# A change to a kernel

A Trainium2 kernel in raw Bass. Each change is traced through the code before it is run; then its result is given, and at the end why.

## The inputs

From the reference program:

~~~python
kernel_name = 'mk_gnn_preln_d1_gnn_r8_b2c915'
_drawn_inputs = setup_inputs
def setup_inputs(seed: int=0):
    np.random.seed(seed)
    _w = jnp.asarray
    def _rec_inputs():
        import jax
        import jax.numpy as jnp
        _gk = jax.random.key(seed)
        x = -0.000202 + 1 * jax.random.normal(jax.random.fold_in(_gk, 1), (6250, 128), jnp.float32)
        src = jax.random.randint(jax.random.fold_in(_gk, 2), (100000,), 0, 6250, jnp.int32)
        dst = jax.random.randint(jax.random.fold_in(_gk, 3), (100000,), 0, 6250, jnp.int32)
        _o = jnp.argsort(dst, stable=True)
        src = src[_o]
        dst = dst[_o]
        edge_attr_128 = 9.41057e-06 + 1 * jax.random.normal(jax.random.fold_in(_gk, 11), (100000, 128), jnp.float32)
        return (x, src, dst, edge_attr_128)
    x, src, dst, edge_attr_128 = _rec_inputs()
    def _L0_gnn_setup():
        import jax, jax.numpy as jnp
        import numpy as np
        ALPHA = 0.2
        N_NODES = 6250
        N_EDGES = 200000
        IN_F = 128
        OUT_F = 128
        key = jax.random.key(seed)
        k1, k2, k3, k4, k5 = jax.random.split(key, 5)
        x = jax.random.normal(k1, (N_NODES, IN_F), dtype=jnp.float32)
        edge = jax.random.randint(k2, (2, N_EDGES), 0, N_NODES, dtype=jnp.int64)
        edge_embed = jax.random.normal(k3, (N_EDGES, OUT_F), dtype=jnp.float32)
        a = jax.random.normal(k4, (OUT_F, IN_F + OUT_F), dtype=jnp.float32) * (1.414 * np.sqrt(2.0 / (OUT_F + IN_F + OUT_F)))
        a_2 = jax.random.normal(k5, (1, OUT_F), dtype=jnp.float32) * (1.414 * np.sqrt(2.0 / (1 + OUT_F)))
        return {'x': x, 'edge': edge, 'edge_embed': edge_embed, 'a': a, 'a_2': a_2}
    _L0_gnn_all = _L0_gnn_setup()
    _L0_gnn_in = {k: v for k, v in _L0_gnn_all.items() if k in ('a', 'a_2')}
    del _L0_gnn_all
    return {'x': x, 'src': src, 'dst': dst, 'edge_attr_128': edge_attr_128, 'L0_gnn_a': _L0_gnn_in['a'], 'L0_gnn_a_2': _L0_gnn_in['a_2']}
def setup_inputs(seed=0):
    import zlib
    import numpy as np
    out = dict(_drawn_inputs(seed))
    spreads = {}
    factors = {}
    for name, (base, spread) in spreads.items():
        noise = np.random.default_rng([zlib.crc32(name.encode()), seed]).standard_normal(out[name].shape)
        drawn = base * np.exp(spread * noise) if base else spread * noise
        out[name] = jnp.asarray(drawn.astype(out[name].dtype))
    for name, factor in factors.items():
        out[name] = (out[name] * factor).astype(out[name].dtype)
    return out
~~~

## The kernel

This version passes the check below. Parts that the changes do not touch are left out, as marked.

~~~python
from contextlib import ExitStack
import numpy as np
import concourse.bass as bass
from concourse import mybir
ALU = mybir.AluOpType
ACT = mybir.ActivationFunctionType
F32 = mybir.dt.float32
BF16 = mybir.dt.bfloat16
I16 = mybir.dt.int16
I32 = mybir.dt.int32
U32 = mybir.dt.uint32
AX_X = mybir.AxisListType.X
ENGINE = mybir.EngineType
P = 128
NODES, EDGES, FEAT = 6250, 100000, 128
EPS = 1e-5
SLOPE = 0.2
TINY = 1e-12
WINDOWS = -(-NODES // P)
BUCKETS = WINDOWS + 1
LAST_ROWS = NODES - (WINDOWS - 1) * P
COLS = EDGES // P
TAIL = EDGES - COLS * P
GT = 8
RG = 7
RT = GT * RG
ROUNDS = -(-(COLS + 1) // RT)
TILES = ROUNDS * RT
GROUPS = ROUNDS * RG
LAST_FULL = COLS - (GROUPS - 1) * GT
CHUNKS = [2, 4, 4, 3, 1]
assert sum(CHUNKS) == ROUNDS and RT >= BUCKETS - 1
FIRST = [sum(CHUNKS[:c]) for c in range(len(CHUNKS))]
STEP_ROUND = [FIRST[c] + c for c in range(len(CHUNKS))]
STEP_ROUNDS = ROUNDS + len(CHUNKS)
STEPS = STEP_ROUNDS * RG
MAXT = max(CHUNKS) * RT
SLOTS = 2 * RG
ROW = FEAT + 4
PROB, PLACE = FEAT, FEAT + 1
SPAN = 9
BB = 5
ADD_LAG = 2
BACKS = RG
PER_BANK = 3
DVE_HOTS = 4
NO_CHECK = "the table's entries are clamped on chip"
FETCH = 5
AHEAD = 3
PLACE_BUFS = 4
BLOCKS = -(-TILES // P)
PLAN = [
# ... lines 53 to 59 left out
SORTING = ("count", "rank")
def fed_by(entry):
    what, *at = entry
    if what == "feed":
        return at[0], at[1]
    if what == "pairs" and at[4]:
        return at[3], (at[2] - at[1]) * at[4]
    return None
def late_lookups():
    late, sorted_since, last = set(), False, None
    for entry in PLAN:
        if entry[0] in SORTING:
            sorted_since = True
        groups = fed_by(entry)
        if groups:
            if sorted_since and last is not None:
                late.add(groups[0])
            sorted_since, last = False, groups
    return late
LATE = late_lookups()
def stretches(c, r0, r1, g0):
    cuts = {r0, r1} | {r for r in (r1 - 1, CHUNKS[c]) if r0 < r < r1}
    if (c == 0 and r0 == 0) or g0 in LATE:
        cuts.add(r0 + 1)
    cuts = sorted(cuts)
    return list(zip(cuts, cuts[1:]))
def run_feeds(engine, g0, n, feed_group):
    lo, hi = g0 + (g0 in LATE), g0 + n - 1
    if lo > g0 and n > 1:
        feed_group(g0)
    if hi - lo > 1:
        with engine.Fori(lo, hi) as g:
            feed_group(g)
    elif hi > lo:
        feed_group(lo)
    feed_group(hi)
def run_pairs(engine, c, r0, r1, g0, per, step, feed_group):
    after = {(j + 1) * RG // per - 1: j for j in range(per)}
    for lo, hi in stretches(c, r0, r1, g0):
        def body(r):
            for k in range(RG):
                step(c, r, k)
                if k in after:
                    feed_group(g0 - per * r0 + per * r + after[k])
# ... lines 104 to 108 left out
def hot_buffer(k):
    return 2 if k == RG - 1 else k % 2
def gnn_kernel(nc, x, src, edge_attr, a, a_2, out):
    ctx = ExitStack()
    with ctx:
        def sb(name, shape, dt):
            return ctx.enter_context(nc.sbuf_tensor(name, shape, dt))
        def sem(name):
            return ctx.enter_context(nc.semaphore(name))
        ordered = nc.dram_tensor("ordered_rows", [STEPS * GT * P, ROW], F32, kind="Internal").ap()
        self_part = nc.dram_tensor("self_part", [P, WINDOWS * ROW], F32, kind="Internal").ap()
        places = nc.dram_tensor("places", [TILES, P], BF16, kind="Internal").ap()
# ... lines 121 to 124 left out
        hots = sb("hots", [P, 3 * GT, P], F32)
        place_rows = sb("place_rows", [P, PLACE_BUFS, GT * P], BF16)
        place_hot = sb("place_hot", [P, GT * P], BF16)
        window_hot = sb("window_hot", [P, GT, BUCKETS], BF16)
        score_parts = sb("score_parts", [P, 3, BUCKETS], BF16)
# ... lines 130 to 146 left out
        zeros = sb("zeros", [1, PER_BANK * (FEAT + 1)], BF16)
        lane = sb("lane", [P, 1], F32)
        bucket_no = sb("bucket_no", [P, BUCKETS], F32)
        bucket_no_bf = sb("bucket_no_bf", [P, BUCKETS], BF16)
# ... lines 151 to 167 left out
        pair_no = sb("pair_no", [P, MAXT + RT], I16)
        psum_set = sb("psum_set", [65, MAXT + RT + GT], I16)
        hot = sb("hot", [P, BUCKETS * MAXT], BF16)
        count = sb("count", [P, BUCKETS * MAXT], BF16)
        picked = sb("picked", [P, BB * MAXT], F32)
        assert BUCKETS % BB == 0 and RT < MAXT
        rank_i, part_a, part_b, part_c = (picked[:, n * MAXT:(n + 1) * MAXT].bitcast(I32) for n in range(4))
        row_win, row_since, row_wrap = (picked[0:65, n * (MAXT + RT):(n + 1) * (MAXT + RT)] for n in range(3))
        started = count[0:BUCKETS, 0:MAXT + RT]
        a_sb = hots[:, 14:16, :].rearrange("p c f -> p (c f)")
        a2_row = hots[0:1, 16, :]
        ones_row = hots[0:1, 17, :]
        a2_wide = hots[:, 18, :]
        place_bf = hots[:, 0:RG, :].bitcast(BF16).rearrange("p c f -> p (c f)")[:, 0:TILES]
        placeT = hots[:, 20:24, :].bitcast(BF16).rearrange("p c f -> p (c f)")[:, 0:BLOCKS * P]
        stats = feed[:, (SLOTS * GT - 3) * ROW:(SLOTS * GT - 3) * ROW + 6 * WINDOWS]
        psum = ctx.enter_context(nc.psum_tensor("psum", [P, 8 * 512], F32))
        psum_sets = psum[:, 0:6 * 512].rearrange("p (s b f) -> p s b f", s=2, b=3)
        SCORES = 6
        SUMS, SHIFTS, BEFORE, FIRST_TILE = 0, 400, 450, 504
        CONSTS, EDGE_W, NUMBERS, LANES, ZERO = 7, 0, FEAT, 192, 192 + P
        assert FEAT + BUCKETS <= LANES
        assert SUMS + MAXT + RT <= SHIFTS and BEFORE + BUCKETS < FIRST_TILE < 512
        def ranks(c, lo, n, rows=P):
            return bank(7 if c == 0 else SCORES, lo, n, rows)
        def bank(b, lo, n, rows=P):
            return psum[0:rows, b * 512 + lo:b * 512 + lo + n]
        names = """x_loaded a_loaded src_loaded pool_set released landed fed vec hots_done ends_done shift_done picks_done picks_added
            bases_done first_done started_done pairs_done table_done place_made placeT_done placeT_copied place_stored
            weights_step weights_copied consts_done stats_done mean_done var_done std_done rstd_done centred_done
            centredT_done centredT_copied self_done self_copied self_saved parts_done acc_zero
            edge_dots place_hot_done window_hot_done chosen_done zed_done node_scores leaky_done prob_done tagged
            dve_hot apart_done act_hot step_done rest_zero acc_done inv_done scaled_done scaledT_done scaledT_copied
            out_ready self_added result_done final_loaded stored""".split()
        (x_loaded, a_loaded, src_loaded, pool_set, released, landed, fed, vec, hots_done, ends_done, shift_done, picks_done, picks_added,
         bases_done, first_done, started_done, pairs_done, table_done, place_made, placeT_done, placeT_copied, place_stored,
         weights_step, weights_copied, consts_done, stats_done, mean_done, var_done, std_done, rstd_done, centred_done,
         centredT_done, centredT_copied, self_done, self_copied, self_saved, parts_done, acc_zero,
         edge_dots, place_hot_done, window_hot_done, chosen_done, zed_done, node_scores, leaky_done, prob_done, tagged,
         dve_hot, apart_done, act_hot, step_done, rest_zero, acc_done, inv_done, scaled_done, scaledT_done, scaledT_copied,
         out_ready, self_added, result_done, final_loaded, stored) = (sem(n) for n in names)
        load_sem = [sem(f"load{k}") for k in range(RG)]
        place_sem = [sem(f"place{k}") for k in range(RG)]
        filled = [sem(f"filled{c}") for c in range(len(CHUNKS))]
        scattered = [sem(f"scattered{k}") for k in range(RG)]
        back_sem = [sem(f"back{k}") for k in range(RG)]
        feed_g = feed[:, :].rearrange("p (g r) -> p g r", r=GT * ROW)
        back_g = back[:, :].rearrange("p (g r) -> p g r", r=GT * ROW)
        edge_cols = edge_attr[0:COLS * P, :].rearrange("(p t) f -> p t f", t=COLS)
        ordered_g = ordered.rearrange("(g p u) r -> g p (u r)", p=P, u=GT)
        acc_w = acc[:, :].rearrange("p (w r) -> p w r", r=ROW)
        fin_x = feed[:, WINDOWS * ROW:2 * WINDOWS * ROW].rearrange("p (w r) -> p w r", r=ROW)
        stage = hots[:, 0:RG, :]
        stageT = hots[:, RG:2 * RG, :]
        def x_windows(dst):
            whole = x[0:(WINDOWS - 1) * P, :].rearrange("(w p) f -> p w f", p=P)
            return ((dst[:, 0:WINDOWS - 1, 0:FEAT], whole),
                    (dst[0:LAST_ROWS, WINDOWS - 1, 0:FEAT], x[(WINDOWS - 1) * P:NODES, :]))
        PRODUCT, ADD = 32, 64
        LAST_WIN, LAST_OUT = (BUCKETS - 1) * ROW, 5 * 512 + (PER_BANK - 1) * (FEAT + 1)
        def load_values(engine, S, what, n, most):
            _, vals = nc.values_load_multi_w_load_instructions(
                table[what:what + 1, bass.ds(S * GT, n)], engines=[engine],
                min_val=0, max_val=most, skip_runtime_bounds_check_because=NO_CHECK)
            return [nc.s_assert_within(v, 0, most, skip_runtime_bounds_check_because=NO_CHECK) for v in vals]
        def step_no(c, r, k):
            return (STEP_ROUND[c] + r) * RG + k
        def row_tags(slot):
            return feed_g[:, bass.ds(slot, 1), :].rearrange("p g (u r) -> p (g u) r", r=ROW)
        FILL_AHEAD = 7
        for c in range(1, len(CHUNKS)):
            for r in range(FIRST[c], FIRST[c] + CHUNKS[c]):
                assert r >= ROUNDS - 2 or r + FILL_AHEAD >= STEP_ROUND[c] + CHUNKS[c] + 1
        block = ctx.enter_context(nc.Block())
        @block.sync
        def _(sp):
            def load(g, slot, k):
                sp.dma_start(row_tags(slot)[:, :, 0:FEAT], edge_cols[:, bass.ds(g * GT, GT), :])\
                  .then_inc(load_sem[k], 16)
            def load_places(g, k):
                rows = places[bass.ds(g * GT, GT), :].rearrange("(a t) p -> a (t p)", a=1)
                sp.dma_start(place_rows[:, bass.ds(g % PLACE_BUFS, 1), :].rearrange("p a n -> p (a n)"),
                             rows.to_broadcast([P, GT * P])).then_inc(place_sem[k], 16)
            sp.dma_start(src_row[:, 0:COLS], src[0:COLS * P].rearrange("(p t) -> p t", t=COLS)).then_inc(src_loaded, 16)
            sp.wait_ge(pool_set, 1)
# ... lines 253 to 258 left out
            def fill(r, c):
                sp.dma_start(ordered_g[bass.ds(r * RG, RG), :, :].rearrange("g p r -> p g r"),
                             empty[:, :, :].to_broadcast([P, RG, GT * ROW])).then_inc(filled[c], 16)
            fill_chunk = [c for c in range(len(CHUNKS)) for _ in range(CHUNKS[c] + 1)]
# ... lines 263 to 276 left out
            def pass_on(r, k, first, last=False):
                g = r * RG + k
                sp.wait_ge(load_sem[k], 16 * (r + 1))
                sp.wait_ge(place_sem[k], 16 * (r + 1))
                sp.sem_inc(landed, 1)
                if last and k + AHEAD >= RG:
                    return
                if not first or k + AHEAD >= PLACE_BUFS:
                    sp.wait_ge(place_hot_done, g + AHEAD - PLACE_BUFS + 1)
                load_places(g + AHEAD, (k + AHEAD) % RG)
            fills = CHUNKS[0] + 1
# ... lines 288 to 301 left out
            def later_round(r, c):
                fill(r + FILL_AHEAD, c)
                for k in range(RG):
                    pass_on(r, k, False)
                    sp.wait_ge(scattered[k], 16 * GT * r)
                    load((r + 1) * RG + k, ((r + 1) % 2) * RG + k, k)
# ... lines 308 to 346 left out
        def _(pool):
# ... lines 348 to 353 left out
            pool.iota(bucket_no_bf[:, :], [[1, BUCKETS]], base=0, channel_multiplier=0,
                      allow_small_or_imprecise_dtypes=True).then_inc(pool_set, 1)
            pool.iota(lane[:, :], [[1, 1]], base=0, channel_multiplier=1,
                      allow_small_or_imprecise_dtypes=True).then_inc(pool_set, 1)
            pool.memset(below[:, :], 1.0).then_inc(pool_set, 1)
# ... lines 359 to 385 left out
            def scatter_round(r, parity):
                for k in range(RG):
                    slot = parity * RG + k
                    pool.wait_ge(fed, r * RG + k + 1)
                    if not isinstance(r, int) or r > 0:
                        pool.wait_ge(scattered[k], r * (16 * GT))
                    pool.sem_inc(released, 1)
                    for u in range(GT):
                        n = slot * GT + u
                        pool.indirect_dma_start(
                            out=ordered, out_offset=bass.IndirectOffsetOnAxis(ap=dest[:, n:n + 1], axis=0),
                            in_=feed[:, n * ROW:(n + 1) * ROW], in_offset=None,
                        ).then_inc(scattered[k], 16)
            for c in range(len(CHUNKS)):
                pool.wait_ge(filled[c], 16 * (CHUNKS[c] + 1))
                lo, hi = FIRST[c], FIRST[c] + CHUNKS[c]
                if c == 0 or hi - lo < 3:
                    for r in range(lo, hi):
                        scatter_round(r, r % 2)
# ... lines 405 to 413 left out
        def _(act):
# ... lines 415 to 427 left out
            def constants():
                act.wait_ge(table_done, 1)
                act.wait_ge(pool_set, 26)
                act.copy(bank(CONSTS, EDGE_W, FEAT), edge_w[:, :]).then_inc(consts_done, 1)
                act.copy(bank(CONSTS, NUMBERS, BUCKETS), bucket_no[:, :]).then_inc(consts_done, 1)
                act.copy(bank(CONSTS, LANES, P), lanes[:, :]).then_inc(consts_done, 1)
                act.copy(bank(CONSTS, ZERO, 1), score_parts[:, 0, 0:1]).then_inc(consts_done, 1)
            def nodes():
                act.wait_ge(var_done, 1)
                act.activation(rstd[:, :], moments[:, :, 1], ACT.Sqrt, bias=eps_col[:, :]).then_inc(std_done, 1)
                act.wait_ge(rstd_done, 1)
                with act.Fori(0, WINDOWS // RG) as i:
                    for k in range(RG):
                        w = RG * i + k
                        act.activation(stage[:, k, :], acc[:, bass.ds(w * ROW, FEAT)], ACT.Relu,
                                       bias=moments[:, bass.ds(w, 1), 0:1].rearrange("p w m -> p (w m)"))\
                           .then_inc(centred_done, 1)
                    for k in range(RG):
                        act.wait_ge(centredT_done, RG * i + k + 1)
                        act.copy(stageT[:, k, :], bank(k, 0, P)).then_inc(centredT_copied, 1)
                    for k in range(RG):
                        w = RG * i + k
                        act.wait_ge(self_done, w + 1)
                        act.activation(acc[:, bass.ds(w * ROW, FEAT + 1)], bank(k, P, FEAT + 1), ACT.Copy,
                                       scale=rstd[:, bass.ds(w, 1)]).then_inc(self_copied, 1)
                act.wait_ge(self_copied, WINDOWS)
                act.dma_start(self_part, acc[:, 0:WINDOWS * ROW]).then_inc(self_saved, 16)
            def scale_rows(g):
                tags = row_tags(g % SLOTS)
                act.wait_ge(leaky_done, g + 1)
                act.activation(tags[:, :, PROB], leaky[:, bass.ds(g % 2, 1), :].rearrange("p a t -> p (a t)"),
                               ACT.Exp, scale=-1.0).then_inc(prob_done, 1)
                act.activation(tags[:, :, PLACE], place16[:, bass.ds(g * GT, GT)], ACT.Copy).then_inc(tagged, 1)
                act.activation(dest[:, bass.ds((g % SLOTS) * GT, GT)], src_row[:, bass.ds(g * GT, GT)], ACT.Copy)
                act.wait_ge(prob_done, g + 1)
                for u in range(GT):
                    emb = tags[:, u, 0:FEAT]
                    last = act.activation(emb, emb, ACT.Copy, scale=tags[:, u, PROB:PROB + 1])
                last.then_inc(fed, 1)
            def feed_group(g):
                if not isinstance(g, int) or (g > 0 and g not in LATE):
                    scale_rows(g - 1)
                if isinstance(g, int) and (g == GROUPS - 1 or g + 1 in LATE):
                    scale_rows(g)
            def read_back(S, k):
                act.dma_start(back_g[:, k:k + 1, :],
                              ordered_g[bass.ds(S, 1), :, :].rearrange("g p r -> p g r")).then_inc(back_sem[k], 16)
            def start_chunk(c):
                if c > 0:
                    act.wait_ge(step_done, STEP_ROUND[c] * RG - RG + FETCH)
                for q in range(RG):
                    act.wait_ge(scattered[q], 16 * GT * (FIRST[c] + CHUNKS[c]))
                for q in range(FETCH):
                    read_back(STEP_ROUND[c] * RG + q, q)
            def step(c, r, k):
                S = step_no(c, r, k)
                if not isinstance(S, int) or S >= 2:
                    act.wait_ge(step_done, S - 1)
                if k + FETCH < RG:
                    read_back(S + FETCH, k + FETCH)
                elif not isinstance(r, int) or r < CHUNKS[c]:
                    read_back(S + FETCH, k + FETCH - RG)
                act.wait_ge(back_sem[k], 16 * (STEP_ROUND[c] + r + 1))
                if isinstance(S, int) and S == 0:
                    act.wait_ge(pool_set, 26)
                    act.wait_ge(self_saved, 16)
                if not isinstance(S, int) or S > 0:
                    act.wait_ge(act_hot, S)
                tags = back_g[:, k, :].rearrange("p (u r) -> p u r", r=ROW)
                for u in range(DVE_HOTS, GT):
                    v = u - DVE_HOTS
                    act.activation(apart[:, v * P:(v + 1) * P], lanes[:, :], ACT.Abs, bias=tags[:, u, PLACE:PLACE + 1],
                                   scale=-1.0).then_inc(apart_done, 1)
                act.wait_ge(apart_done, (S + 1) * (GT - DVE_HOTS))
                u0 = hot_buffer(k) * GT
                act.activation(hots[:, u0 + DVE_HOTS:u0 + GT, :].rearrange("p u n -> p (u n)"), apart[:, :], ACT.Relu,
                               bias=1.0, scale=-1.0).then_inc(act_hot, 1)
            for what, *at in PLAN:
                if what == "stats":
                    nodes()
                    constants()
                elif what == "feed":
                    run_feeds(act, *at, feed_group)
                elif what == "pairs":
                    if at[1] == 0:
                        start_chunk(at[0])
                    run_pairs(act, *at, step, feed_group)
            act.wait_ge(inv_done, 1)
            with act.Fori(0, WINDOWS // RG) as i:
                for k in range(RG):
                    w = RG * i + k
                    act.activation(stage[:, k, :], acc[:, bass.ds(w * ROW, FEAT)], ACT.Copy,
                                   scale=inv[:, bass.ds(w, 1)]).then_inc(scaled_done, 1)
                for k in range(RG):
                    act.wait_ge(scaledT_done, RG * i + k + 1)
                    act.copy(stageT[:, k, :], bank(k, 0, P)).then_inc(scaledT_copied, 1)
        @block.tensor
        def _(pe):
            pe.wait_ge(pool_set, 21)
            pe.wait_ge(place_made, 1)
            for b in range(BLOCKS):
                n = min(P, TILES - b * P)
                pe.matmul(bank(b, 0, P, n), place_bf[:, b * P:b * P + n], ident_bf[:, :], start=True, stop=True)\
                  .then_inc(placeT_done, 1)
            pe.wait_ge(a_loaded, 32)
            pe.wait_ge(placeT_copied, BLOCKS)
            pe.transpose(bank(SCORES, 128, P), a_sb[:, 0:FEAT], ident[:, :])
            pe.transpose(bank(SCORES, 256, P), a_sb[:, FEAT:2 * FEAT], ident[:, :])
            pe.matmul(bank(SCORES, 384, P), a2_row, ones_row, start=True, stop=True).then_inc(weights_step, 1)
            pe.wait_ge(weights_copied, 3)
            pe.matmul(bank(SCORES, 0, 1), a_sb[:, 0:FEAT], a2_wide[:, 0:1], start=True, stop=True)
            pe.matmul(bank(SCORES, P, P), a2_wide, a_sb[:, FEAT:2 * FEAT], start=True, stop=True)\
              .then_inc(weights_step, 1)
            def rank_sums(c):
                pe.wait_ge(ends_done, c + 1)
                pe.matmul(ranks(c, SHIFTS, BUCKETS), below[:, :], ends[:, 1:BUCKETS + 1], start=True, stop=False)
                pe.matmul(ranks(c, SHIFTS, BUCKETS), above[:, :], ends[:, 0:BUCKETS], start=False, stop=True)
                pe.matmul(ranks(c, BEFORE, BUCKETS + 1), ones_bf[:, :], ends[:, :], start=True, stop=True)\
                  .then_inc(shift_done, 1)
            def first_tiles(c):
                pe.wait_ge(bases_done, c + 1)
                pe.matmul(ranks(c, FIRST_TILE, 1, BUCKETS), tiles_before[0:1, :], ident[0:1, 0:1], start=True, stop=True)\
                  .then_inc(first_done, 1)
            def pick_sums(c, i):
                tiles = CHUNKS[c] * RT
                first = isinstance(i, int) and i == 0
                for k in range(BB):
                    pe.wait_ge(picks_done, c * BUCKETS + i * BB + k + 1)
                    pe.matmul(ranks(c, SUMS, tiles), ident[:, :], picked[:, k * tiles:(k + 1) * tiles],
                              start=first and k == 0, stop=k == BB - 1, skip_group_check=True)\
                      .then_inc(picks_added, 1)
            def table_sums(c):
                npairs = CHUNKS[c] * RT + RT
                pe.wait_ge(started_done, c + 1)
                pe.matmul(ranks(c, SUMS, npairs, 65), ones_bf[0:BUCKETS, 0:65], started[:, 0:npairs],
                          start=True, stop=True).then_inc(pairs_done, 1)
            def products(i):
                for k in range(RG):
                    pe.wait_ge(centred_done, RG * i + k + 1)
                    pe.transpose(bank(k, 0, P), stage[:, k, :], ident[:, :]).then_inc(centredT_done, 1)
                for k in range(RG):
                    pe.wait_ge(centredT_copied, RG * i + k + 1)
                    pe.matmul(bank(k, P, FEAT + 1), stageT[:, k, :], A1w[:, :], start=True, stop=True)\
                      .then_inc(self_done, 1)
            def look_up(g):
                pe.wait_ge(place_hot_done, g + 1)
                for u in range(GT):
                    for part in range(3):
                        last = pe.matmul(bank(SCORES, u * BUCKETS, BUCKETS), place_hot[:, u * P:(u + 1) * P],
                                         score_parts[:, part, :], start=part == 0, stop=part == 2)
                last.then_inc(node_scores, 1)
            def feed_group(g):
                if not isinstance(g, int) or (g < GROUPS - 1 and g + 1 not in LATE):
                    look_up(g + 1)
            ahead = {}
            def step(c, r, k):
                S = step_no(c, r, k)
                outs = ahead.pop(k) if k > 0 else load_values(ENGINE.PE, S, PRODUCT, GT, LAST_OUT)
                if not isinstance(S, int) or S >= 2:
                    pe.wait_ge(acc_done, S - 1)
                if isinstance(S, int) and S == 0:
                    pe.wait_ge(rest_zero, 1)
                pe.matmul(psum_sets[:, bass.ds(S % 2, 1), 0, 0:PER_BANK * (FEAT + 1)], zeros[:, 0:P], zeros[:, :],
                          start=True, stop=False, skip_group_check=True)
                for u in range(GT):
                    if u == 0:
                        pe.wait_ge(dve_hot, S + 1)
                    if u == DVE_HOTS:
                        pe.wait_ge(act_hot, S + 1)
                    if u == GT // 2:
                        if k + 1 < RG:
                            ahead[k + 1] = load_values(ENGINE.PE, step_no(c, r, k + 1), PRODUCT, GT, LAST_OUT)
                    n = (k * GT + u) * ROW
                    last = pe.matmul(psum[:, bass.ds(outs[u], FEAT + 1)], hots[:, hot_buffer(k) * GT + u, :],
                                     back[:, n:n + FEAT + 1], start=False, stop=u == GT - 1,
                                     skip_group_check=True)
                last.then_inc(step_done, 1)
            sorted_c = None
            for what, *at in PLAN:
                groups = fed_by((what, *at))
                if groups and groups[0] in LATE:
                    if sorted_c is not None:
                        pe.wait_ge(table_done, sorted_c + 1)
                    look_up(groups[0])
# ... lines 612 to 638 left out
                elif what == "pairs":
                    if at[1] == 0:
                        pe.wait_ge(table_done, at[0] + 1)
                    run_pairs(pe, *at, step, feed_group)
            pe.wait_ge(acc_done, STEPS)
            def last_products(i):
                for k in range(RG):
                    pe.wait_ge(scaled_done, RG * i + k + 1)
                    if not isinstance(i, int) or i > 0:
                        pe.wait_ge(result_done, RG * (i - 1) + k + 1)
                    pe.transpose(bank(k, 0, P), stage[:, k, :], ident[:, :]).then_inc(scaledT_done, 1)
                for k in range(RG):
                    pe.wait_ge(scaledT_copied, RG * i + k + 1)
                    pe.matmul(bank(k, P, P), stageT[:, k, :], A2T[:, :], start=True, stop=True).then_inc(out_ready, 1)
            last_products(0)
# ... lines 654 to 656 left out
        def _(dve):
            made = [0]
            def done(ins):
                made[0] += 1
                ins.then_inc(vec, 1)
                dve.wait_ge(vec, made[0])
            dve.wait_ge(src_loaded, 32)
            dve.wait_ge(pool_set, 22)
            tmp = picked[:, 0:TILES].bitcast(I32)
            done(dve.tensor_scalar(tmp, src_row[:, :], 7, None, ALU.arith_shift_right))
            done(dve.tensor_copy(bucket[:, :], tmp))
            done(dve.tensor_scalar(tmp, src_row[:, :], P - 1, None, ALU.bitwise_and))
            dve.tensor_copy(place_bf, tmp).then_inc(place_made, 1)
            dve.tensor_copy(place16[:, :], tmp).then_inc(vec, 1)
# ... lines 671 to 673 left out
            def count_chunk(c):
# ... lines 675 to 680 left out
                dve.tensor_tensor(hot[:, 0:flat].rearrange("p (b t) -> p b t", t=tiles),
                                  bucket[:, t0:t0 + tiles].rearrange("p (a t) -> p a t", a=1).to_broadcast(shape),
                                  numbers.rearrange("p (b a) -> p b a", a=1).to_broadcast(shape),
                                  ALU.is_equal).then_inc(hots_done, 1)
                dve.wait_ge(hots_done, c + 1)
                done(dve.tensor_tensor_scan(count[:, 0:flat], hot[:, 0:flat], none, 0.0, ALU.add, ALU.max))
                by_bucket = count[:, 0:flat].rearrange("p (b t) -> p b t", t=tiles)
                dve.tensor_copy(ends[:, 1:BUCKETS + 1], by_bucket[:, :, tiles - 1]).then_inc(ends_done, 1)
            def rank_chunk(c):
# ... lines 690 to 693 left out
                done(dve.scalar_tensor_tensor(out=window_tiles_i[:, :], in0=before[:, 1:], scalar=float(P - 1),
                                              in1=rows_before[:, 0:BUCKETS], op0=ALU.add, op1=ALU.subtract))
                done(dve.tensor_scalar(window_tiles_i[:, :], window_tiles_i[:, :], (P - 1).bit_length(), None,
                                       ALU.arith_shift_right))
                done(dve.tensor_scalar(window_tiles[:, :], window_tiles_i[:, :], 1.0, None, ALU.max))
                done(dve.tensor_tensor_scan(tiles_to[:, :], window_tiles[:, :], window_tiles[:, :], 0.0, ALU.add, ALU.max))
                done(dve.tensor_tensor(tiles_before[:, :], tiles_to[:, :], window_tiles[:, :], ALU.subtract))
# ... lines 701 to 727 left out
                done(dve.tensor_tensor(pa, pa, pc, ALU.bitwise_or))
                done(dve.tensor_scalar(src_row[:, t0:t0 + tiles], pa, float(STEP_ROUND[c] * RT * P), None, ALU.add))
                npairs = tiles + RT
                dve.tensor_scalar(started[:, 0:npairs], pair_no[0:BUCKETS, 0:npairs], first_tile[:, :], None, ALU.is_ge)\
                   .then_inc(started_done, 1)
                dve.wait_ge(pairs_done, c + 1)
                win, since, wrap = (v[:, 0:npairs] for v in (row_win, row_since, row_wrap))
                done(dve.tensor_scalar(win, ranks(c, SUMS, npairs, 65), -1.0, None, ALU.add))
                s0 = STEP_ROUND[c] * RG
                steps = win.rearrange("q (s n) -> q s n", n=GT)
# ... lines 738 to 740 left out
                done(dve.tensor_tensor(passed, steps, steps[:, :, 0:1].to_broadcast([65, npairs // GT, GT]), ALU.subtract))
                dve.tensor_scalar(adds[:, :, 0], steps[ADD:ADD + 1, :, 0], row, None, ALU.mult).then_inc(vec, 1)
                dve.tensor_scalar(adds[:, :, 1], passed[ADD:ADD + 1, :, GT - 1], row, None, ALU.mult).then_inc(vec, 1)
                dve.tensor_scalar(wrap, since, float(PER_BANK), float(512 - PER_BANK * wide), ALU.is_ge, ALU.mult)\
                   .then_inc(vec, 1)
# ... lines 746 to 755 left out
            def node_stats():
                dve.wait_ge(x_loaded, 32)
                dve.wait_ge(pool_set, 25)
                for w in range(WINDOWS):
                    dve.bn_stats(stats[:, w * 6:(w + 1) * 6], acc[:, w * ROW:w * ROW + FEAT]).then_inc(stats_done, 1)
                dve.wait_ge(stats_done, WINDOWS)
                both = stats.rearrange("p (w s) -> p w s", s=6)
                mean, var, half_gap = moments[:, :, 0], moments[:, :, 1], kept[:, :]
                dve.tensor_tensor(mean, both[:, :, 1], both[:, :, 4], ALU.add).then_inc(vec, 1)
                dve.tensor_tensor(half_gap, both[:, :, 1], both[:, :, 4], ALU.subtract).then_inc(vec, 1)
                dve.tensor_tensor(var, both[:, :, 2], both[:, :, 5], ALU.add).then_inc(vec, 1)
                made[0] += 3
                dve.wait_ge(vec, made[0])
                done(dve.tensor_scalar(mean, mean, -0.5, None, ALU.mult))
                done(dve.tensor_scalar(half_gap, half_gap, 0.5, None, ALU.mult))
                done(dve.tensor_tensor(half_gap, half_gap, half_gap, ALU.mult))
                dve.scalar_tensor_tensor(out=var, in0=var, scalar=1.0 / FEAT, in1=half_gap, op0=ALU.mult,
                                         op1=ALU.add).then_inc(var_done, 1)
                dve.wait_ge(std_done, 1)
                dve.reciprocal(rstd[:, :], rstd[:, :]).then_inc(rstd_done, 1)
            def nodes():
                dve.wait_ge(consts_done, 4)
                start_group(0)
                dve.wait_ge(self_copied, WINDOWS)
                full, rest = acc_w[:, 0:WINDOWS, FEAT], score_rest[:, 0:WINDOWS]
                done(dve.tensor_copy(score_parts[:, 0, 0:WINDOWS], full))
                done(dve.tensor_tensor(rest, full, score_parts[:, 0, 0:WINDOWS], ALU.subtract))
                done(dve.tensor_copy(score_parts[:, 1, 0:WINDOWS], rest))
                done(dve.tensor_tensor(rest, rest, score_parts[:, 1, 0:WINDOWS], ALU.subtract))
                dve.tensor_copy(score_parts[:, 2, 0:WINDOWS], rest).then_inc(parts_done, 1)
            def start_group(g):
                slot = g % SLOTS
                dve.wait_ge(landed, g + 1)
                dve.tensor_scalar(place_hot[:, :], place_rows[:, bass.ds(g % PLACE_BUFS, 1), :].rearrange("p a n -> p (a n)"),
                                  lane[:, :], None, ALU.is_equal).then_inc(place_hot_done, 1)
                shape = [P, GT, BUCKETS]
                dve.tensor_tensor(window_hot[:, :, :],
                                  bank(CONSTS, NUMBERS, BUCKETS).rearrange("p (a w) -> p a w", a=1).to_broadcast(shape),
                                  bucket[:, bass.ds(g * GT, GT)].rearrange("p (t a) -> p t a", a=1).to_broadcast(shape),
                                  ALU.is_equal).then_inc(window_hot_done, 1)
                for u in range(GT):
                    dve.scalar_tensor_tensor(out=junk[:, u, :],
                                             in0=feed[:, bass.ds((slot * GT + u) * ROW, FEAT)],
                                             scalar=1.0, in1=bank(CONSTS, EDGE_W, FEAT), op0=ALU.mult, op1=ALU.mult,
                                             accum_out=chosen[:, u, BUCKETS:BUCKETS + 1]).then_inc(edge_dots, 1)
            def end_group(g):
                dve.wait_ge(node_scores, g + 1)
                dve.wait_ge(window_hot_done, g + 1)
                dve.tensor_tensor(chosen[:, :, 0:BUCKETS],
                                  bank(SCORES, 0, GT * BUCKETS).rearrange("p (t w) -> p t w", w=BUCKETS),
                                  window_hot[:, :, :], ALU.mult).then_inc(chosen_done, 1)
                dve.wait_ge(chosen_done, g + 1)
                dve.wait_ge(edge_dots, (g + 1) * GT)
                if not isinstance(g, int) or g > 0:
                    dve.wait_ge(leaky_done, g)
                dve.tensor_reduce(zed[:, :], chosen[:, :, :], axis=AX_X, op=ALU.add).then_inc(zed_done, 1)
                dve.wait_ge(zed_done, g + 1)
                if not isinstance(g, int) or g > 1:
                    dve.wait_ge(prob_done, g - 1)
                dve.scalar_tensor_tensor(out=leaky[:, bass.ds(g % 2, 1), :].rearrange("p a t -> p (a t)"),
                                         in0=zed[:, :], scalar=SLOPE, in1=zed[:, :],
                                         op0=ALU.mult, op1=ALU.max).then_inc(leaky_done, 1)
            def feed_group(g):
                end_group(g)
                if not isinstance(g, int) or g < GROUPS - 1:
                    start_group(g + 1)
            def add_step(S, first_win, others):
                sums = acc[:, bass.ds(first_win, SPAN * ROW)]\
                    .rearrange("p (b w r) -> p b w r", b=SPAN // PER_BANK, w=PER_BANK)[:, :, :, 0:FEAT + 1]
                new = psum_sets[:, bass.ds(S % 2, 1), :, 0:PER_BANK * (FEAT + 1)]\
                    .rearrange("p s b (w f) -> p (s b) w f", w=PER_BANK)
                def wait():
                    dve.wait_ge(step_done, S + 1)
                    if not isinstance(S, int) or S > 0:
                        dve.wait_ge(acc_done, S)
                with dve.If(others >= PER_BANK * ROW):
                    wait()
# ... lines 833 to 836 left out
                wait()
                dve.tensor_tensor(sums[:, 0], sums[:, 0], new[:, 0], ALU.add).then_inc(acc_done, 1)
            def step(c, r, k):
                S = step_no(c, r, k)
                lag = not isinstance(S, int) or S >= ADD_LAG
                if isinstance(S, int) and S == 0:
                    dve.wait_ge(self_saved, 16)
                    dve.memset(psum_sets[:, :, 1:, 0:PER_BANK * (FEAT + 1)], 0.0).then_inc(rest_zero, 1)
                    dve.memset(acc[:, :], 0.0).then_inc(acc_zero, 1)
                    dve.wait_ge(acc_zero, 1)
# ... lines 847 to 852 left out
                dve.tensor_tensor(hots[:, u0:u0 + DVE_HOTS, :],
                                  bank(CONSTS, LANES, P).rearrange("p (a n) -> p a n", a=1).to_broadcast(shape),
                                  tags[:, 0:DVE_HOTS, PLACE:PLACE + 1].to_broadcast(shape),
                                  ALU.is_equal).then_inc(dve_hot, 1)
            for what, *at in PLAN:
                if what == "count":
# ... lines 859 to 869 left out
            for S in range(STEPS - ADD_LAG, STEPS):
                first, others = load_values(ENGINE.DVE, S, ADD, 2, LAST_WIN)
                add_step(S, first, others)
            dve.wait_ge(acc_done, STEPS)
            total = acc_w[:, 0:WINDOWS, PROB]
            done(dve.tensor_scalar(denom[:, :], total, 0.0, TINY, ALU.is_equal, ALU.mult))
            done(dve.tensor_tensor(denom[:, :], denom[:, :], total, ALU.add))
            dve.reciprocal(inv[:, :], denom[:, :]).then_inc(inv_done, 1)
            dve.wait_ge(inv_done, 1)
            done(dve.tensor_tensor(kept[:, :], total, inv[:, :], ALU.mult))
            dve.wait_ge(final_loaded, 48)
            with dve.Fori(0, WINDOWS // RG) as i:
                for k in range(RG):
                    w = RG * i + k
                    xw = feed[:, bass.ds((WINDOWS + w) * ROW, FEAT)]
                    dve.scalar_tensor_tensor(out=xw, in0=feed[:, bass.ds(w * ROW, FEAT)],
                                             scalar=kept[:, bass.ds(w, 1)], in1=xw, op0=ALU.mult,
                                             op1=ALU.add).then_inc(self_added, 1)
                for k in range(RG):
                    w = RG * i + k
                    xw = feed[:, bass.ds((WINDOWS + w) * ROW, FEAT)]
                    dve.wait_ge(out_ready, w + 1)
                    dve.wait_ge(self_added, w + 1)
                    dve.tensor_tensor(xw, xw, bank(k, P, P), ALU.add).then_inc(result_done, 1)
_INS = [("x", F32), ("src", I32), ("edge_attr_128", F32), ("L0_gnn_a", F32), ("L0_gnn_a_2", F32)]
def kernel(x, src, dst, edge_attr_128, L0_gnn_a, L0_gnn_a_2):
# ... lines 896 to 900 left out
    for name, dt in _INS:
        arr = np.ascontiguousarray(given[name])
        arrays[f"in_{name}"] = arr
        args.append(nc.dram_tensor(f"in_{name}", arr.shape, dt, kind="ExternalInput").ap())
    args.append(nc.dram_tensor("out_0", (NODES, FEAT), F32, kind="ExternalOutput").ap())
# ... lines 906 to 909 left out
~~~

## The check

Each version is built for the chip and then run in the instruction-level simulator with its race detector on. The run must end, and the outputs must be finite and agree with the reference within bounds. A version can fail by a data race, a semaphore race, a deadlock, NaN or inf, wrong values, a read of memory that it has not written, or a refusal by the build. The simulator fills memory that was never written with NaN and refuses most reads of bytes that still belong to an earlier tile.

## Change 1, to the kernel above

~~~diff
--- before.py
+++ after.py
@@ -197,14 +197,14 @@
             weights_step weights_copied consts_done stats_done mean_done var_done std_done rstd_done centred_done
             centredT_done centredT_copied self_done self_copied self_saved parts_done acc_zero
             edge_dots place_hot_done window_hot_done chosen_done zed_done node_scores leaky_done prob_done tagged
-            dve_hot apart_done act_hot step_done rest_zero acc_done inv_done scaled_done scaledT_done scaledT_copied
+            place_apart dve_hot apart_done act_hot step_done rest_zero acc_done inv_done scaled_done scaledT_done scaledT_copied
             out_ready self_added result_done final_loaded stored""".split()
         (x_loaded, a_loaded, src_loaded, pool_set, released, landed, fed, vec, hots_done, ends_done, shift_done, picks_done, picks_added,
          bases_done, first_done, started_done, pairs_done, table_done, place_made, placeT_done, placeT_copied, place_stored,
          weights_step, weights_copied, consts_done, stats_done, mean_done, var_done, std_done, rstd_done, centred_done,
          centredT_done, centredT_copied, self_done, self_copied, self_saved, parts_done, acc_zero,
          edge_dots, place_hot_done, window_hot_done, chosen_done, zed_done, node_scores, leaky_done, prob_done, tagged,
-         dve_hot, apart_done, act_hot, step_done, rest_zero, acc_done, inv_done, scaled_done, scaledT_done, scaledT_copied,
+         place_apart, dve_hot, apart_done, act_hot, step_done, rest_zero, acc_done, inv_done, scaled_done, scaledT_done, scaledT_copied,
          out_ready, self_added, result_done, final_loaded, stored) = (sem(n) for n in names)
         load_sem = [sem(f"load{k}") for k in range(RG)]
         place_sem = [sem(f"place{k}") for k in range(RG)]
@@ -464,7 +464,17 @@
                     emb = tags[:, u, 0:FEAT]
                     last = act.activation(emb, emb, ACT.Copy, scale=tags[:, u, PROB:PROB + 1])
                 last.then_inc(fed, 1)
+            def place_group(g):
+                act.wait_ge(landed, g + 1)
+                rows = place_rows[:, bass.ds(g % PLACE_BUFS, 1), :].rearrange("p a n -> p (a n)")
+                if not isinstance(g, int) or g > 0:
+                    act.wait_ge(node_scores, g)
+                act.activation(place_hot[:, :], rows, ACT.Abs, bias=lane[:, :], scale=-1.0).then_inc(place_apart, 1)
+                act.wait_ge(place_apart, g + 1)
+                act.activation(place_hot[:, :], place_hot[:, :], ACT.Relu, bias=1.0, scale=-1.0).then_inc(place_hot_done, 1)
             def feed_group(g):
+                if not isinstance(g, int) or g < GROUPS - 1:
+                    place_group(g + 1)
                 if not isinstance(g, int) or (g > 0 and g not in LATE):
                     scale_rows(g - 1)
                 if isinstance(g, int) and (g == GROUPS - 1 or g + 1 in LATE):
@@ -506,6 +516,7 @@
                 if what == "stats":
                     nodes()
                     constants()
+                    place_group(0)
                 elif what == "feed":
                     run_feeds(act, *at, feed_group)
                 elif what == "pairs":
@@ -786,8 +797,6 @@
             def start_group(g):
                 slot = g % SLOTS
                 dve.wait_ge(landed, g + 1)
-                dve.tensor_scalar(place_hot[:, :], place_rows[:, bass.ds(g % PLACE_BUFS, 1), :].rearrange("p a n -> p (a n)"),
-                                  lane[:, :], None, ALU.is_equal).then_inc(place_hot_done, 1)
                 shape = [P, GT, BUCKETS]
                 dve.tensor_tensor(window_hot[:, :, :],
                                   bank(CONSTS, NUMBERS, BUCKETS).rearrange("p (a w) -> p a w", a=1).to_broadcast(shape),
~~~

### Trace

1. The diff, in order.
   - Both name lists: a new semaphore `place_apart`, at the same position before `dve_hot` in the string and in the tuple.
   - ACT: a new `place_group(g)` waits on `landed` and `node_scores`, reads `place_rows` and `lane`, writes `place_hot` twice, and increments `place_apart` and `place_hot_done`.
   - ACT `feed_group(g)`: calls `place_group(g + 1)` ahead of `scale_rows(g - 1)`, for g below 97.
   - ACT plan, "stats": `place_group(0)` after `constants()`.
   - DVE `start_group`: the `tensor_scalar` that wrote `place_hot` and incremented `place_hot_done` is gone. `wait_ge(landed, g + 1)` stays.

2. Constants. COLS = 781, RT = 56, ROUNDS = 14, GROUPS = 98, BUCKETS = 50. The name list gives 63 semaphores with the new one. The indexed ones are 7+7+5+7+7 = 33, so 96 in all, below 256. The string and tuple orders agree, so every handle keeps its meaning. No buffer is added.

3. Are the operands legal, and the values right? `place_rows` is bf16 in SBUF, `lane` is an F32 [P,1] bias and `place_hot` is bf16 in SBUF, which ACT reads and writes. Places are 0 to 127, so Abs gives integers 0 to 127, exact in bf16. Relu(1 - d) gives 1 at d = 0 and 0 elsewhere. This equals the removed `is_equal` result. `scale=-1.0` with `bias=lane` gives lane minus place, as wanted.

4. Who writes `lane` before ACT reads it? Pool writes it with an iota that increments `pool_set`. `constants()` has already done `act.wait_ge(pool_set, 26)` before `place_group(0)`. Closed by that wait.

5. The read-after-write between the two activations: the first increments `place_apart`, and `act.wait_ge(place_apart, g + 1)` precedes the second. For g = 0, 1, 97 the counts are 1, 2, 98, one increment per group. Closed.

6. `place_rows` reuse. SP refills a buffer after `sp.wait_ge(place_hot_done, g + AHEAD - PLACE_BUFS + 1)`, that is `place_hot_done >= g` before loading group g + 3 into the buffer of group g - 1. The increment comes from the second activation, issued only after the first has completed its reads. Closed.

7. `place_hot` reuse: one buffer, read by PE in `look_up(g)`. `place_group(g)` waits `node_scores >= g`, so look-ups 0 to g-1 have completed: group 1 waits for 1, group 50 for 50, group 97 for 97. PE completes matmuls in order and the increment sits on the last. Closed.

8. Can the engines wait in a ring? For g = 0: ACT `place_group(0)` needs `landed >= 1`, which SP gives after its loads. PE `look_up(0)` then raises `node_scores` to 1, and ACT `place_group(1)` needs `node_scores >= 1` and `landed >= 2`. In a middle trip g = 50, `place_group(51)` needs `node_scores >= 51`, from `look_up(50)`, which needs `place_hot_done >= 51`, made in the previous ACT trip. Row loads for group 51 depend on `scattered` of a group 14 earlier, and place loads on `place_hot_done` of an earlier group. At a LATE boundary PE waits `table_done` before `look_up(groups[0])` if `sorted_c` is set; DVE's sorting does not need the later ACT group. The last call is `place_group(97)` from `feed_group(96)`. The printed lines show no cycle; lines of the plan and of `run_pairs` are left out.

9. The removed DVE instruction also carried order. What else did its `place_hot_done` stand for? The DVE queue ran `end_group(g)` and then `start_group(g + 1)`. In `end_group(g)` the read of `bank(SCORES, 0, GT * BUCKETS)`, 400 fp32 columns of bank 6, increments `chosen_done`, and `dve.wait_ge(chosen_done, g + 1)` follows. So `place_hot_done = g + 2` used to arrive only once that read had completed.

10. PE writes the same 400 columns in `look_up(g + 1)`: `pe.matmul(bank(SCORES, u * BUCKETS, BUCKETS), ...)`. Its only wait there is `pe.wait_ge(place_hot_done, g + 1)` with that argument, value g + 2. Bank 6 has no second buffer. Does the new producer of that count wait for the DVE read?

11. First trip, g = 0. PE finishes `look_up(0)` and sets `node_scores = 1`. Two engines are released by this same value: DVE at `dve.wait_ge(node_scores, g + 1)`, which goes on to read bank 6, and ACT in `place_group(1)` at `act.wait_ge(node_scores, g)`. ACT then waits `landed >= 2`, runs Abs and Relu, and raises `place_hot_done` to 2. PE starts `look_up(1)` into bank 6. No step of this path waits on `chosen_done` or `leaky_done` of group 0.

12. Could another ACT wait close it? `scale_rows` waits `leaky_done`, which implies the scores were read. In `feed_group(g)` the call is `scale_rows(g - 1)`, waiting `leaky_done >= g`, and it comes after `place_group(g + 1)`. Before `place_group(g + 1)` ACT has passed only `scale_rows(g - 2)`, so `leaky_done >= g - 1`: groups up to g - 2. For g = 50 the read of group 50 needs `chosen_done = 51`, while ACT knows at most group 48. Not closed.

13. Could `landed` close it? `landed >= g + 2` comes from SP, which waits on `load_sem`, `place_sem`, `place_hot_done` of earlier groups and `scattered` from about two rounds back. None depends on DVE's read of group g. PE `feed_group` holds only `look_up(g + 1)`. In the paired phases, PE `step` waits (`acc_done`, `dve_hot`, `act_hot`) sit between some look-ups, but the plain feed path has none.

14. Does duration order it? The two ACT passes cover 1024 elements each, near 1 µs apiece, and the DVE read is 400 elements. DVE may still be in the eight edge-dot instructions of `start_group(g)` when `node_scores` arrives, so the read can start late. In any case timing is not an order. The Trainium skill's PSUM page warns that a TensorE write and a VectorE read of one bank and quadrant at once raise a collision, and that a semaphore must guard the bank.

15. LATE groups: before the first look-up after a sort PE has waited on `ends_done` (after a count) or `table_done` (after a rank), issued by DVE after earlier score reads, so that boundary is ordered. The look-ups inside each feed are not.

16. Weighing: values, buffer reuse on `place_hot` and `place_rows`, and the counts all hold. The fault is the lost link from DVE's read of bank 6 (`chosen_done`) to PE's overwrite in the next look-up, present from group 0 to group 1 on every schedule as an unordered pair. Wrong values could follow if PE overtakes, but the race detector should meet the unordered pair first. The forecast is a data race on PSUM bank 6.

Verdict before the run: it fails with a data race (chance of passing: 4 in 100).

### Result

The version failed with a data race.

~~~text
PsumBankConflict: PSUM bank conflict (core 0): PE WRITE(psum) and the earlier DVE READ(psum) both use PSUM bank 6, partitions 0-31, and nothing orders them: the earlier instruction is DVE instruction #157 and engine PE is only synchronized with DVE instructions through #156.
Prior Instruction I-16948 : DVE TensorTensor wait:S[window_hot_done]>=1 out=[dt.float32@chosen_set:[[408, 128], [51, 8], [1, 50]]] in=[dt.float32@psum_set+3072:[[4096, 128], [1, 400]], dt.bfloat16@window_hot_set:[[400, 128], [1, 400]]] op=AluOpType.mult  update:S[chosen_done]++1
Current Instruction I-7162 :  PE Matmult wait:S[place_hot_done]>=2 out=[dt.float32@psum_set+3072:[[4096, 128], [1, 50]]] in=[dt.bfloat16@score_parts_set:[[150, 128], [1, 50]], dt.bfloat16@place_hot_set:[[1024, 128], [1, 128]]] start_tensor_calc=True stop_tensor_calc=False tile_size=(128, 128) tile_position=(0, 0) 
~~~

## Trying a fix

Steps 10 and 11 found this pair. The PE write waiting `place_hot_done` >= 2 is `look_up(1)`; the earlier bank 6 read, DVE #157, updates `chosen_done` in `end_group(0)`. PE is ordered only through #156. `look_up` must wait for that read itself, covering every caller.

~~~diff
--- before.py
+++ after.py
@@ -583,4 +583,6 @@
             def look_up(g):
                 pe.wait_ge(place_hot_done, g + 1)
+                if not isinstance(g, int) or g > 0:
+                    pe.wait_ge(chosen_done, g)
                 for u in range(GT):
                     for part in range(3):
~~~

`chosen_done` rises once per group, so `look_up(g)` waiting for g covers reads 0 to g - 1: `look_up(1)` waits for 1, `look_up(97)` for 97. DVE needs only `look_up(g - 1)` for that count, and the kernel before the change had the same dependence, so no ring is expected. ACT still makes the one-hots. The remaining risk is another order that DVE's `place_hot_done` carried in left-out lines; the printed reuse of `stats` and `feed` stays ordered. Chance of passing: 88 in 100.

The patched version passed the check.

The run confirms the ordering cure: no race and no deadlock was found; the patched version was not run on a chip. The patch cures the fault and keeps the one-hots on ACT. It gives up only overlap of DVE's score read with the next look-up, which bank 6 forbids. The forecast's "DVE needs only `look_up(g - 1)`" is too narrow: `chosen_done` = g also rests on SP's `landed` and, through `end_group(g - 2)`, on ACT's `prob_done`. Its claim on `stats` and `feed` leans partly on left-out SP lines.

## Why change 1 failed

The deciding rule is on the Trainium skill's PSUM page: two engines on one bank and quadrant need an order. Before the change DVE's own queue gave it, since `dve.wait_ge(chosen_done, g + 1)` stood before the `place_hot_done` increment of `start_group(g + 1)`.

A chip would be exposed too. If the accesses overlap, the page gives `PSUM_COLLISION`, status 1004 and mostly wrong data for the reader; if PE runs wholly ahead, DVE reads the next group's scores.

The trace in hindsight. The forecast before the run was right, and steps 9 to 12 decided it.

Step 11 puts two waits in the wrong order: in `place_group` the wait on `landed` stands before the wait on `node_scores`. Both must pass before Abs, and neither depends on DVE's read of the group, so the path holds.

Step 12 is too general. It says that before `place_group(g + 1)` ACT has passed only `scale_rows(g - 2)`. For a g in `LATE`, `feed_group(g - 1)` has also called `scale_rows(g - 1)`, so ACT knows groups up to g - 1. That still leaves out group g, so the conclusion stands. The recounts hold: 63 + 33 = 96 semaphores, 98 groups, 400 columns, and at g = 50 ACT knows group 48 at most, or 49 if 50 is in `LATE`.

Step 15 rests on left-out lines, since what raises `table_done` is not printed. Step 8 says itself that plan and `run_pairs` lines are missing. The pass of the patched version, which keeps the ACT code, settles in the simulator the doubts of steps 3 to 8 on values, reuse and deadlock.

To carry over. When the instruction that raises a semaphore moves to another engine, list every earlier access of its old queue and every wait that queue had passed before it, here the read of PSUM bank 6 marked by `chosen_done`. Check that each consumer that relied on that order still gets it by some path, for example from the new producer or from a wait of its own.
